# A change to a kernel

A Trainium2 kernel in Tile. Each change is traced through the code before it is run; then its result is given, and at the end why.

## The inputs

From the reference program:

~~~python
kernel_name = 'mk_conv_preact_d4_conv_nhwc128_e787d1'
~~~

The reference program's inputs, by name, type and shape:

~~~text
x: float32 [2, 128, 128, 128]
L0_conv_Wq: float32 [128, 128]
L0_conv_bq: float32 [128]
L0_conv_Wk: float32 [128, 128]
L0_conv_bk: float32 [128]
L0_conv_Wv: float32 [128, 128]
L0_conv_bv: float32 [128]
L0_conv_Wp: float32 [128, 128]
L0_conv_bp: float32 [128]
L0_conv_bias_table: float32 [2209, 4]
L1_conv_w1: float32 [128, 128, 16, 2]
L1_conv_w2: float32 [128, 128, 16, 2]
L1_conv_ff_w0: float32 [128, 512]
L1_conv_ff_b0: float32 [512]
L1_conv_ff_w1: float32 [512, 128]
L1_conv_ff_b1: float32 [128]
L1_conv_ln_g: float32 [128]
L1_conv_ln_b: float32 [128]
L2_conv_Wf: float32 [128, 128]
L2_conv_bf: float32 [128]
L2_conv_Wi: float32 [128, 128]
L2_conv_bi: float32 [128]
L2_conv_Wd: float32 [128, 128]
L2_conv_bd: float32 [128]
L2_conv_A_real: float32 [64, 7, 7]
L2_conv_A_imag: float32 [64, 7, 7]
L2_conv_B_real: float32 [64, 7, 7]
L2_conv_B_imag: float32 [64, 7, 7]
L3_conv_W_in: float32 [512, 128]
L3_conv_conv_w: float32 [256, 1, 3, 3]
L3_conv_conv_b: float32 [256]
L3_conv_x_proj_w: float32 [4, 40, 256]
L3_conv_dt_proj_w: float32 [4, 256, 8]
L3_conv_dt_proj_b: float32 [4, 256]
L3_conv_A_logs: float32 [1024, 16]
L3_conv_Ds: float32 [1024]
L3_conv_ln_w: float32 [256]
L3_conv_ln_b: float32 [256]
L3_conv_W_out: float32 [128, 256]
~~~

## The kernel

This version passes the check below. Parts that the changes do not touch are left out, as marked.

~~~python
import math
from contextlib import ExitStack, contextmanager
import numpy as np
import concourse.bass as bass
import concourse.tile as tile
from concourse import mybir
F32 = mybir.dt.float32
AF = mybir.ActivationFunctionType
ALU = mybir.AluOpType
PSUM = bass.MemoryType.PSUM
DRAM = bass.MemoryType.DRAM
P = 128
NB = 2
C = 128
HW = 128
NTOK = HW * HW
# ... lines 17 to 20 left out
class Consts:
    def __init__(self, ctx, tc, ins):
        nc = tc.nc
        pool = ctx.enter_context(tc.tile_pool(name="consts", bufs=1))
        self.ident = pool.tile([P, P], F32, name="ident")
        nc.sync.dma_start(self.ident, ins["c_ident"])
# ... lines 27 to 32 left out
def rsqrt_of(nc, out, in_, eps, mhalf):
    nc.gpsimd.tensor_scalar(out, in_, eps, None, ALU.add)
    nc.gpsimd.tensor_tensor(out, out, mhalf, ALU.pow)
def group_affine(tc, cs, small, psum, stats, scale, shift, tag, ps_tag="gn_ps"):
    nc = tc.nc
    mv = small.tile([P, 2], F32, name=f"gn_mv_{tag}", tag="gn_mv")
    nc.vector.bn_aggr(mv, stats)
    gm = psum.tile([P, 512], F32, name=f"gn_m_{tag}", tag=ps_tag)
    nc.tensor.matmul(gm[:, 0:1], cs.group, mv[:, 0:1], start=True, stop=True)
    mean = small.tile([P, 1], F32, name=f"gn_mean_{tag}", tag="gn_mean")
    nc.vector.tensor_copy(mean, gm[:, 0:1])
    dev = small.tile([P, 1], F32, name=f"gn_dev_{tag}", tag="gn_dev")
    nc.vector.tensor_tensor(dev, mv[:, 0:1], mean, ALU.subtract)
    var = small.tile([P, 1], F32, name=f"gn_var_{tag}", tag="gn_var")
    nc.vector.scalar_tensor_tensor(var, dev, dev, mv[:, 1:2], ALU.mult, ALU.add)
    gv = psum.tile([P, 512], F32, name=f"gn_v_{tag}", tag=ps_tag)
    nc.tensor.matmul(gv[:, 0:1], cs.group, var, start=True, stop=True)
    gvar = small.tile([P, 1], F32, name=f"gn_gv_{tag}", tag="gn_gv")
# ... lines 51 to 56 stand in the diff
    HP = HW + 2 * HS
    NW = HW // WS
    qscale = HD ** -0.5
# ... lines 60 to 70 stand in the diff
        wt = {}
        for k in ("q", "k", "v", "p"):
            wt[k] = w.tile([P, P], F32, name=f"w{k}T")
            nc.sync.dma_start(wt[k], ins[f"w{k}T"])
        bcol = {}
        for k in ("q", "k", "v"):
            bcol[k] = w.tile([P, 1], F32, name=f"b{k}col")
            nc.sync.dma_start(bcol[k], cols_of(ins[f"L0_conv_b{k}"], P))
        bias = w.tile([P, 2, NH, 1024], F32, name="relbias")
        tab = ins["table_rev"]
        for qt in range(2):
            for h in range(NH):
                for r in range(4):
                    ry = HS + 4 * qt + r
                    src = bass.AP(
                        tab.tensor,
                        tab.offset + h * tab.shape[1] + 736 - 31 - 47 * ry,
# ... lines 88 to 94 stand in the diff
        nc.vector.tensor_copy(bvx, bcol["v"].to_broadcast([P, P]))
        bprow = w.tile([P, P], F32, name="bprow")
        nc.sync.dma_start(bprow, rows_of(ins["L0_conv_bp"], P))
        rowps = ps_m.tile([P, 512], F32, name="rowps", tag="misc")
        nc.tensor.matmul(rowps[:, 0:P], bvx, wt["p"], start=True, stop=True)
        rowb = w.tile([P, P], F32, name="rowb")
# ... lines 101 to 110 stand in the diff
                )
# ... lines 112 to 259 stand in the diff
    with ExitStack() as ctx:
        pool = lambda name, bufs, **kw: ctx.enter_context(tc.tile_pool(name=name, bufs=bufs, **kw))
        w = pool("l1_w", 1)
        gtp = pool("l1_gt", 1)
        small = pool("l1_small", 2)
        d48 = w.tile([P, 48], F32, name="d48")
        nc.sync.dma_start(d48, ins["c_dft"])
        bd = w.tile([P, 512], F32, name="bd")
        nc.sync.dma_start(bd, ins["c_idft"])
        wsp = []
        for d in range(2):
            t = w.tile([P, 4096], F32, name=f"wsp{d}")
            nc.scalar.dma_start(t, ins[f"L1_conv_w{d + 1}"].rearrange("i o k r -> i (o k r)"))
            wsp.append(t.rearrange("i (o k r) -> i o k r", k=NM, r=2))
# ... lines 274 to 283 left out
        sc = w.tile([P, NB], F32, name="sc1")
        sh = w.tile([P, NB], F32, name="sh1")
        with tc.tile_pool(name="l1_gn_ps", bufs=1, space=PSUM) as gps:
            for b in range(NB):
                group_affine(tc, cs, small, gps, stats1[b], sc[:, b : b + 1], sh[:, b : b + 1], f"l1_{b}")
        sh0 = w.tile([P, NB], F32, name="sh1m0")
        nc.vector.tensor_scalar(sh0, sh, math.sqrt(HW), None, ALU.mult)
        for b in range(NB):
            gts = []
            with tc.tile_pool(name=f"l1_x_{b}", bufs=3) as xpool, \
                 tc.tile_pool(name=f"l1_f_{b}", bufs=2) as fpool, \
                 tc.tile_pool(name=f"l1_psa_{b}", bufs=2, space=PSUM) as psa:
                for d in range(2):
                    f = fpool.tile([P, 48, HW], F32, name=f"f_{b}_{d}", tag="f")
                    for blk in range(8):
                        n0 = blk * 16
                        xl = xpool.tile([P, 16, C], F32, name=f"xd_{b}_{d}_{blk}", tag="xd")
                        if d == 0:
                            nc.sync.dma_start(xl, x1[b, n0 : n0 + 16].rearrange("h w c -> w h c"))
                        else:
                            nc.sync.dma_start(xl, x1[b, :, n0 : n0 + 16, :])
                        for g in range(2):
                            fps = psa.tile([P, 8, 48], F32, name=f"fps_{b}_{d}_{blk}_{g}", tag="fps")
                            for j in range(8):
                                nc.tensor.matmul(
                                    fps[:, j, :], xl[:, 8 * g + j, :], d48, start=True, stop=True
                                )
                            n1 = n0 + 8 * g
                            nc.scalar.activation(
                                f[:, :, n1 : n1 + 8].rearrange("c k n -> c n k"), fps,
                                AF.Copy, scale=sc[:, b : b + 1],
                            )
                    nc.vector.tensor_scalar(f[:, 0, :], f[:, 0, :], sh0[:, b : b + 1], None, ALU.add)
                    gm = fpool.tile([P, HW, NCOMP], F32, name=f"gm_{b}_{d}", tag="gm")
                    for k in range(NM):
                        wr, wi = wsp[d][:, :, k, 0], wsp[d][:, :, k, 1]
                        fr, fi, nfi = f[:, k, :], f[:, NM + k, :], f[:, 2 * NM + k, :]
                        mps = psa.tile([P, 2, HW], F32, name=f"mps_{b}_{d}_{k}", tag="mps")
# ... lines 322 to 329 left out
                    for g in range(8):
                        tps = psa.tile([P, 4, P], F32, name=f"gtp_{b}_{d}_{g}", tag="gtps")
                        for j in range(4):
                            n0 = 4 * (4 * g + j)
                            nc.tensor.transpose(
                                tps[:, j, :], gm[:, n0 : n0 + 4, :].rearrange("o n k -> o (n k)"), cs.ident
                            )
                        if g % 2:
                            nc.vector.tensor_copy(gt[:, 4 * g : 4 * g + 4, :], tps)
                        else:
                            nc.scalar.copy(gt[:, 4 * g : 4 * g + 4, :], tps)
                    gts.append(gt)
            with tc.tile_pool(name=f"l1_acc_{b}", bufs=1) as accp, \
                 tc.tile_pool(name=f"l1_m_{b}", bufs=2) as mp, \
                 tc.tile_pool(name=f"l1_psb_{b}", bufs=2, space=PSUM) as psb, \
                 tc.tile_pool(name=f"l1_psc_{b}", bufs=1, space=PSUM) as psc:
                acc = accp.tile([P, HW, HW], F32, name=f"acc_{b}")
                for d in (1, 0):
                    for g in range(32):
                        ips = psb.tile([P, 4, HW], F32, name=f"ips_{b}_{d}_{g}", tag="ips")
# ... lines 350 to 352 left out
                        if d == 1:
                            nc.scalar.copy(
                                acc[:, :, 4 * g : 4 * g + 4].rearrange("o h w -> o w h"), ips
                            )
                        else:
                            part = acc[:, 4 * g : 4 * g + 4, :]
                            nc.vector.tensor_tensor(part, part, ips, ALU.add)
                for tb in range(32):
# ... lines 361 to 364 left out
                    src = acc[:, 4 * tb : 4 * tb + 4, :].rearrange("o h w -> o (h w)")
                    for j in range(4):
                        hps = psb.tile([P, 512], F32, name=f"hps_{t}_{j}", tag="hps")
                        nc.tensor.matmul(hps, fw0[:, j * P : (j + 1) * P], src, start=True, stop=True)
                        nc.scalar.activation(h1[:, j, :], hps, AF.Relu, bias=fb0[:, j : j + 1])
                    ops = psb.tile([P, 4, C], F32, name=f"ops1_{t}", tag="ops1")
                    for r in range(4):
                        for j in range(4):
                            nc.tensor.matmul(
                                ops[:, r, :], h1[:, j, r * P : (r + 1) * P], fw1[:, j, :],
# ... lines 375 to 378 left out
                    nc.vector.tensor_tensor(h2, ops, wide(rows["ff_b1"]), ALU.add)
                    st = mp.tile([P, 4, 6], F32, name=f"st1_{t}", tag="st1")
                    mv = mp.tile([P, 4, 2], F32, name=f"mv1_{t}", tag="mv1")
                    for r in range(4):
                        nc.vector.bn_stats(st[:, r, :], h2[:, r, :])
# ... lines 384 to 393 left out
                    xo = mp.tile([P, 4, C], F32, name=f"xo1_{t}", tag="xo1")
                    nc.vector.tensor_tensor(xo, h2, xr, ALU.add)
                    nc.sync.dma_start(x2[b, 4 * tb : 4 * tb + 4].rearrange("r w c -> w r c"), xo)
                    xps = psc.tile([P, 4, P], F32, name=f"xps1_{t}", tag="xps1")
# ... lines 398 to 400 left out
def layer2(tc, cs, ins, x2, x3, stats2, stats3):
    nc = tc.nc
    R = 4
    HC = C // 2
    with ExitStack() as ctx:
        pool = lambda name, bufs, **kw: ctx.enter_context(tc.tile_pool(name=name, bufs=bufs, **kw))
        w = pool("l2_w", 1)
        two = pool("l2_two", 2)
        ps_g = pool("l2_ps_g", 2, space=PSUM)
        ps_t = pool("l2_ps_t", 2, space=PSUM)
# ... lines 411 to 436 left out
        for b in range(NB):
            sc = two.tile([P, 1], F32, name=f"sc2_{b}", tag="sc2")
            sh = two.tile([P, 1], F32, name=f"sh2_{b}", tag="sh2")
# ... lines 440 to 451 left out
        for it in range(HW // R):
# ... lines 453 to 456 left out
            xl = full("xl")
# ... lines 458 to 467 left out
                aps = ps_t.tile([P, 2, 2 * C], F32, name=f"aps_{it}_{g}", tag="tps")
# ... lines 469 to 476 left out
            rec = two.tile([P, R, HC], F32, name=f"rec2_{it}", tag="rec2")
# ... lines 478 to 483 left out
            for g in range(2):
                tps = ps_t.tile([P, 4, P], F32, name=f"tps2_{it}_{g}", tag="tps")
# ... lines 486 to 514 left out
            nc.vector.scalar_tensor_tensor(de, de, 0.0, v, ALU.max, ALU.add)
# ... lines 516 to 523 left out
            nc.vector.tensor_tensor(v[:, :, hi], t1[:, :, hi], t2[:, :, hi], ALU.add)
# ... lines 525 to 530 left out
            for step in range(4):
# ... lines 532 to 534 left out
                nc.vector.tensor_tensor(t1, t1, t2, ALU.add)
                if step < 3:
# ... lines 537 to 539 left out
                    nc.gpsimd.tensor_tensor(tr, dm[:, :, lo], dm[:, :, hi], ALU.add)
                    both = lambda a: a.unsqueeze(2).to_broadcast([P, G, 2, HC])
                    half = lambda a: a.rearrange("p g (r c) -> p g r c", r=2)
                    nc.scalar.activation(dm, dm, AF.Square)
                    nc.vector.tensor_tensor(half(dm), half(dm), both(bc), ALU.add)
                    nc.vector.tensor_tensor(half(om), half(om), both(tr), ALU.mult)
                nc.vector.tensor_tensor(v, v, t1, ALU.add)
            xo = full("xo")
            nc.vector.tensor_tensor(xo, xl, v, ALU.add)
            for b in range(NB):
                nc.sync.dma_start(
                    x3[b, u0 : u0 + R].rearrange("r w c -> w r c"), xo[:, b * R : (b + 1) * R, :]
                )
                xps = ps_x.tile([P, 4, P], F32, name=f"xps2_{it}_{b}", tag="xps2")
                for r in range(R):
                    nc.tensor.transpose(xps[:, r, :], xo[:, b * R + r, :], cs.ident)
                nc.vector.bn_stats(stats3[b][:, it, :], xps.rearrange("p a b -> p (a b)"))
def layer3_conv(tc, cs, ins, x3, xs, xst, sc, sh):
    nc = tc.nc
    with ExitStack() as ctx:
        pool = lambda name, bufs, **kw: ctx.enter_context(tc.tile_pool(name=name, bufs=bufs, **kw))
        w = pool("l3a_w", 1)
        one = pool("l3a_one", 1)
        two = pool("l3a_two", 2)
        ps_t = pool("l3a_ps_t", 2, space=PSUM)
        ps_c = pool("l3a_ps_c", 4, space=PSUM)
# ... lines 566 to 572 left out
        for b in range(NB):
            for hg in range(4):
# ... lines 575 to 582 left out
                end = min(32 * hg + 33, HW)
                while r < end:
                    n = min(4, end - r)
                    xl = two.tile([P, 4, C], F32, name=f"x3l_{b}_{hg}_{r}", tag="x3l")
                    nc.sync.dma_start(xl[:, 0:n, :], x3[b, r : r + n].rearrange("r w c -> w r c"))
                    tps = ps_t.tile([P, 4, P], F32, name=f"x3t_{b}_{hg}_{r}", tag="x3t")
                    for j in range(n):
                        nc.tensor.transpose(tps[:, j, :], xl[:, j, :], cs.ident)
                    p0 = r - 32 * hg + 1
                    nc.vector.tensor_scalar(
                        xpad[:, p0 : p0 + n, 1:129], tps[:, 0:n, :],
                        sc[:, b : b + 1], sh[:, b : b + 1], ALU.mult, ALU.add,
                    )
                    r += n
                xw = two.tile([P, 2, 4, 32, 32], F32, name=f"xw_{b}_{hg}", tag="xw")
                for g in range(8):
                    for e in range(2):
                        cps = ps_c.tile([P, 4, HW], F32, name=f"cps_{b}_{hg}_{g}_{e}", tag="cps")
                        for tap in range(9):
                            dy, dx = tap // 3, tap % 3
                            nc.tensor.matmul(
                                cps, cw[:, tap, e * P : (e + 1) * P],
                                xpad[:, 4 * g + dy : 4 * g + dy + 4, dx : dx + HW],
                                start=(tap == 0), stop=(tap == 8),
                            )
                        for r in range(4):
                            nc.scalar.activation(
                                xw[:, e, :, 4 * g + r, :],
                                cps[:, r, :].rearrange("p (g w) -> p g w", w=32),
                                AF.Silu, bias=cb[:, e : e + 1],
                            )
                xv = one.tile([P, 2, 4, 32, 32], F32, name=f"xv_{b}_{hg}", tag="xv")
                for wg in range(4):
                    t = f"{b}_{hg}_{wg}"
                    for e in range(2):
                        nc.gpsimd.tensor_copy(
                            xv[:, e, wg], xw[:, e, wg].rearrange("p h w -> p w h")
                        )
                        nc.sync.dma_start(
                            xs[0, b, hg, wg, :, e, :], xw[:, e, wg].rearrange("p h w -> p (h w)")
# ... lines 623 to 625 left out
                        )
                    xt = two.tile([P, 8, 256], F32, name=f"xt_{t}", tag="xt")
                    for g in range(4):
                        tps = ps_t.tile([P, 2, 2, P], F32, name=f"xtps_{t}_{g}", tag="x3t")
                        for j in range(2):
                            for e in range(2):
                                h0 = 4 * (2 * g + j)
                                nc.tensor.transpose(
                                    tps[:, j, e, :],
                                    xw[:, e, wg, h0 : h0 + 4, :].rearrange("p h w -> p (h w)"),
                                    cs.ident,
                                )
                        nc.vector.tensor_copy(
# ... lines 639 to 663 stand in the diff
    with ExitStack() as ctx:
        pool = lambda name, bufs, **kw: ctx.enter_context(tc.tile_pool(name=name, bufs=bufs, **kw))
        w = pool("l3b_w", 1)
        one = pool("l3b_one", 1)
        two = pool("l3b_two", 2)
        three = pool("l3b_three", 3)
        four = pool("l3b_four", 4)
        ps_u = pool("l3b_ps_u", 3, space=PSUM)
        ps_y = pool("l3b_ps_y", 1, space=PSUM)
        ps_m = pool("l3b_ps_m", 3, space=PSUM)
        dr = pool("l3b_dr", 3, space=DRAM)
        tc.keep_in_program_order(
            nc.scalar.preload_act_table_set("natural_log_exp_and_others")
# ... lines 677 to 685 left out
        for i in range(2):
# ... lines 687 to 689 left out
            xds.append(t)
        dsk = w.tile([P, 2, 2, 2], F32, name="dsk")
        nc.sync.dma_start(dsk.rearrange("p a b c -> p (a b c)"), cols_of(ins["L3_conv_Ds"], 1024))
        nc.vector.tensor_tensor(dsk[:, 0], dsk[:, 0], dsk[:, 1], ALU.add)
        na = w.tile([P, 4, 32], F32, name="na")
        nc.sync.dma_start(na, ins["A_logs_t"])
        nc.scalar.activation(na, na, AF.Exp)
        nc.vector.tensor_scalar(na, na, -1.0, None, ALU.mult)
        parts = [
            (b, order + 2 * back, s, sub)
            for b in range(NB)
# ... lines 701 to 706 left out
        held = {}
# ... lines 708 to 712 left out
        def load_x(i):
# ... lines 714 to 717 left out
            held[i] = {"xc": xc}
        def load_u(i):
            b, k, s, sub = parts[i]
            _, (hg, wg) = place(i)
            ut = one.tile([P, 4, 256], F32, name=f"ut_{tag_of(i)}", tag="ut")
            px = xst[b, hg, wg]
            if k % 2:
                cols = px.rearrange("(h t w) d -> w h t d", h=32, w=4)
                for w4 in range(4):
                    nc.sync.dma_start(
                        ut[32 * w4 : 32 * w4 + 32], cols[w4, :, 4 * sub : 4 * sub + 4, :]
# ... lines 729 to 733 left out
            held[i]["ut"] = ut
        def project(i):
            k = parts[i][1]
            v = held[i]
            xps = ps_m.tile([P, T], F32, name=f"xdps_{tag_of(i)}", tag="misc")
            for e in range(2):
                nc.tensor.matmul(
                    xps[0:NX, :], xpw[:, k, e, :], v["xc"][:, e, :], start=(e == 0), stop=(e == 1)
                )
            v["xps"] = xps
        def projected(i):
            v = held[i]
            xd = xds[i % 2]
            nc.scalar.copy(xd[0:NX, :], v["xps"][0:NX, :])
# ... lines 748 to 750 left out
        def ranks(i):
            k = parts[i][1]
            v = held[i]
            bps = ps_m.tile([P, 4, NX], F32, name=f"btps_{tag_of(i)}", tag="misc")
            for j in range(4):
                nc.tensor.transpose(
                    bps[:, j, :], v["xd"][0:NX, j * P : (j + 1) * P], cs.ident[0:NX, 0:NX]
                )
            dps = []
            for e in range(2):
                ps = ps_m.tile([P, T], F32, name=f"dtps_{tag_of(i)}_{e}", tag="misc")
                nc.tensor.matmul(
                    ps, dtw[:, k, e * P : (e + 1) * P], v["xd"], start=True, stop=True
                )
                dps.append(ps)
            v["bps"], v["dps"] = bps, dps
        def softplus_a(i):
            v = held[i]
# ... lines 769 to 771 left out
            ae = one.tile([P, 2, T], F32, name=f"ae_{t}", tag="ae")
            dl = one.tile([P, 2, T], F32, name=f"dl_{t}", tag="dl")
# ... lines 774 to 777 left out
            nc.scalar.activation(ae, ae, AF.Exp, scale=-1.0)
            v["bt"], v["ae"], v["dl"] = bt, ae, dl
        def softplus_b(i):
            v = held[i]
            up = one.tile([P, 2, T], F32, name=f"up_{tag_of(i)}", tag="up")
            nc.vector.tensor_scalar(up, v["ae"], 1.0, None, ALU.add)
            v["up"] = up
        def softplus_c(i):
            v = held[i]
# ... lines 787 to 793 left out
        def spread(i):
            v = held[i]
            t = tag_of(i)
            nc.vector.tensor_tensor(v["dl"], v["dl"], v["ae"], ALU.subtract)
            dd = dr.tile([2, P, T], F32, name=f"dd_{t}", tag="dd")
            nc.sync.dma_start(dd.rearrange("e p t -> p e t"), v["dl"])
            db = two.tile([P, 8, T], F32, name=f"db_{t}", tag="db")
            for n in range(4):
                src = bass.AP(dd.tensor, dd.offset, [[T, 32], [32 * T, 8], [1, T]])
                nc.sync.dma_start(db[32 * n : 32 * n + 32], src)
            cb = two.tile([P, 4, T], F32, name=f"cb_{t}", tag="cb")
            cd = v["cd"]
            for n in range(4):
                src = bass.AP(cd.tensor, cd.offset + n * T, [[0, 32], [4 * T, 4], [1, T]])
                nc.sync.dma_start(cb[32 * n : 32 * n + 32], src)
            v["db"], v["cb"] = db, cb
        def turn(i):
            v = held[i]
            v["tps"] = []
            for g in range(2):
                tps = ps_m.tile([P, 2, 2, P], F32, name=f"dltps_{tag_of(i)}_{g}", tag="misc")
                for j in range(2):
                    for e in range(2):
                        p0 = (2 * g + j) * P
                        nc.tensor.transpose(tps[:, j, e, :], v["dl"][:, e, p0 : p0 + P], cs.ident)
                v["tps"].append(tps)
        def turned(i):
            v = held[i]
            du = two.tile([P, 4, 256], F32, name=f"du_{tag_of(i)}", tag="du")
            for g in range(2):
                nc.vector.tensor_tensor(
                    du[:, 2 * g : 2 * g + 2, :], v["ut"][:, 2 * g : 2 * g + 2, :],
                    v["tps"][g].rearrange("p j e d -> p j (e d)"), ALU.mult,
                )
            v["du"] = du
# ... lines 829 to 843 left out
        def unturn(i):
            v = held[i]
            v["ytps"] = []
            for g in range(2):
                tps = ps_m.tile([P, 2, 2, P], F32, name=f"ytps_{tag_of(i)}_{g}", tag="misc")
# ... lines 849 to 853 left out
        def store(i):
# ... lines 855 to 862 left out
            if k % 2 == 0:
                dst = ys[b, k].rearrange("(i j) d -> j i d", j=P)[:, i0 : i0 + 4, :]
            else:
                dst = ys[b, k].rearrange("(j i) d -> j i d", i=P)[:, i0 : i0 + 4, :]
# ... lines 867 to 872 left out
        def exponentials(g):
            i, s = divmod(g, 8)
            q, e = divmod(s, 2)
            k = parts[i][1]
            da = three.tile([P, 4, T], F32, name=f"da_{tag_of(i)}_{s}", tag="da")
            for j in range(4):
                c = 8 * q + 4 * e + j
                nc.scalar.activation(
                    da[:, j, :], held[i]["db"][:, 4 * e + j, :], AF.Exp, scale=na[:, k, c : c + 1]
                )
            held[i][("da", s)] = da
        def products(g):
            i, s = divmod(g, 8)
            q, half = divmod(s, 2)
# ... lines 887 to 904 left out
        def sums(g):
# ... lines 906 to 908 left out
            if q == 0:
                v.setdefault("yps", {})[e] = ps_y.tile(
# ... lines 911 to 918 left out
        def tiles(g):
# ... lines 920 to 930 left out
            c0 = 8 * q + 4 * e
# ... lines 932 to 946 left out
            last = hs[:, :, 0:1] if rev else hs[:, :, T - 1 : T]
# ... lines 948 to 952 left out
        slots = 8 * len(parts)
# ... lines 954 to 967 left out
def layer3_out(tc, cs, ins, x3, ys, out, sc, sh):
    nc = tc.nc
    D = 256
    with ExitStack() as ctx:
        pool = lambda name, bufs, **kw: ctx.enter_context(tc.tile_pool(name=name, bufs=bufs, **kw))
        w = pool("l3c_w", 1)
        two = pool("l3c_two", 2)
        ps = pool("l3c_ps", 2, space=PSUM)
# ... lines 976 to 984 left out
        for b in range(NB):
            for it in range(32):
                t = f"{b}_{it}"
                r0 = 4 * it
                xl = two.tile([P, 4, C], F32, name=f"xl3_{t}", tag="xl3")
# ... lines 990 to 995 left out
                tps = ps.tile([P, 4, P], F32, name=f"xt3_{t}", tag="xt3")
# ... lines 997 to 1036 left out
                ops = ps.tile([P, 4, C], F32, name=f"ops3_{t}", tag="ops3")
# ... lines 1038 to 1042 left out
                xo = two.tile([P, 4, C], F32, name=f"xo3_{t}", tag="xo3")
                nc.vector.tensor_tensor(xo, ops, xl, ALU.add)
                nc.sync.dma_start(out[b, r0 : r0 + 4].rearrange("r w c -> w r c"), xo)
def program(tc, ins, out):
    nc = tc.nc
    with ExitStack() as ctx:
        dram = ctx.enter_context(tc.tile_pool(name="scratch", bufs=1, space=DRAM))
        cs = Consts(ctx, tc, ins)
        keep = ctx.enter_context(tc.tile_pool(name="keep", bufs=1))
# ... lines 1052 to 1057 left out
        stats = {}
        for j, n in ((1, 64), (2, 32), (3, 32)):
            stats[j] = [keep.tile([P, n, 6], F32, name=f"stats{j}_{b}") for b in range(NB)]
# ... lines 1061 to 1063 left out
        sc = keep.tile([P, NB], F32, name="sc3")
        sh = keep.tile([P, NB], F32, name="sh3")
        with tc.tile_pool(name="l3_gn", bufs=2) as small, \
# ... lines 1067 to 1079 left out
    two = np.where(k == 0, 1.0, 2.0)
# ... lines 1081 to 1142 left out
~~~

## The check

Each version is built for the chip and then run in the instruction-level simulator with its race detector on. The run must end, and the outputs must be finite and agree with the reference within bounds. A version can fail by a data race, a semaphore race, a deadlock, NaN or inf, wrong values, a read of memory that it has not written, or a refusal by the build. The simulator fills memory that was never written with NaN and refuses most reads of bytes that still belong to an earlier tile. Tile gives a tile its slot at its first write; tiles of one tag take their slots in the order in which the code first writes them, while other ready work may be reordered; a deadlock over slots is found when the kernel is built.

## Change 1, to the kernel above

~~~diff
--- before.py
+++ after.py
@@ -51,6 +51,25 @@
     nc.vector.tensor_copy(gvar, gv[:, 0:1])
     rsqrt_of(nc, scale, gvar, 1e-5, cs.mhalf[:, 0:1])
     nc.vector.tensor_scalar(shift, mean, scale, -1.0, ALU.mult, ALU.mult)
+@contextmanager
+def in_order(tc):
+    cur = tc.nc.cur_bb
+    first = len(cur.bb.instructions)
+    mark = cur.bb.instructions[first - 1]
+    yield
+    assert tc.nc.cur_bb is cur
+    traced = list(cur.bb.instructions)
+    start = next(k for k in reversed(range(len(traced))) if traced[k] is mark) + 1
+    last = {}
+    for i in traced[start:]:
+        prev = last.get(i.engine)
+        if prev is not None:
+            tc.add_manual_dep(
+                i, prev.name,
+                mybir.DependencyInfo(mybir.DependencyClass.NoSync, mybir.DependencyReason.DATA),
+                reason="in_order",
+            )
+        last[i.engine] = i
 def layer0(tc, cs, ins, x, x1, stats1):
     nc = tc.nc
     NH, HD, WS, HS = 4, 32, 16, 8
@@ -60,11 +79,10 @@
     with ExitStack() as ctx:
         pool = lambda name, bufs, **kw: ctx.enter_context(tc.tile_pool(name=name, bufs=bufs, **kw))
         w = pool("l0_w", 1)
-        big = pool("l0_big", 1)
+        one = pool("l0_one", 1)
         two = pool("l0_two", 2)
         three = pool("l0_three", 3)
-        pair = pool("l0_pair", 2)
-        ps_s = pool("l0_ps_s", 2, space=PSUM)
+        ps_s = pool("l0_ps_s", 1, space=PSUM)
         ps_t = pool("l0_ps_t", 2, space=PSUM)
         ps_o = pool("l0_ps_o", 1, space=PSUM)
         ps_m = pool("l0_ps_m", 1, space=PSUM)
@@ -88,7 +106,7 @@
                         [[1, 32], [47, 32], [1, 32]],
                     )
                     p0 = 96 - 32 * r
-                    nc.sync.dma_start(
+                    nc.scalar.dma_start(
                         bias[p0 : p0 + 32, qt, h, :].rearrange("p (a b) -> p a b", b=32), src
                     )
         bvx = w.tile([P, P], F32, name="bvx")
@@ -101,10 +119,78 @@
         nc.vector.tensor_tensor(rowb, rowps[:, 0:P], bprow, ALU.add)
         def turned(a):
             return a.rearrange("p (a q) -> p a q", q=P)[:, :, ::-1]
-        def window(b, wh, ww, xp, kc):
-            t = f"{b}_{wh}_{ww}"
+        stats, affine = {}, {}
+        xs_, kc = {}, {}
+        def stats_load(b, blk):
+            if blk == 0:
+                stats[b] = one.tile([P, 32, 6], F32, name=f"st0_{b}", tag=f"st0_{b}")
+            xl = two.tile([P, 8, C], F32, name=f"xl_{b}_{blk}", tag="xl")
+            nc.sync.dma_start(xl, x[b, blk * 8 : blk * 8 + 8].rearrange("r w c -> w r c"))
+            stats[b, blk] = xl
+        def stats_group(b, blk, g, ps, tag):
+            xl = stats[b, blk]
+            tps = ps.tile([P, 4, P], F32, name=f"xt_{b}_{blk}_{g}", tag=tag)
+            for j in range(4):
+                nc.tensor.transpose(tps[:, j, :], xl[:, 4 * g + j, :], cs.ident)
+            nc.vector.bn_stats(stats[b][:, blk * 2 + g, :], tps.rearrange("p a b -> p (a b)"))
+        def normalise(b):
+            sc = one.tile([P, 1], F32, name=f"sc0_{b}", tag=f"sc0_{b}")
+            sh = one.tile([P, 1], F32, name=f"sh0_{b}", tag=f"sh0_{b}")
+            group_affine(tc, cs, two, ps_m, stats[b], sc, sh, f"l0_{b}", "misc")
+            affine[b] = (sc, sh)
+        def strip_load(b, k, half):
+            r0 = 16 * k - 8 + 8 * half
+            flip = r0 < 0 or r0 >= HW
+            if flip:
+                r0 = 1 if r0 < 0 else HW - 9
+            xl = two.tile([P, 8, C], F32, name=f"xs_{b}_{k}_{half}", tag="xl")
+            nc.sync.dma_start(xl, x[b, r0 : r0 + 8].rearrange("r w c -> w r c"))
+            if half == 0:
+                xs_[b, k] = three.tile([P, WS, HP], F32, name=f"xp_{b}_{k}", tag="xp")
+            xs_[b, k, half] = (xl, flip)
+        def strip_group(b, k, half, g, ps, tag):
+            xl, flip = xs_[b, k, half]
+            sc, sh = affine[b]
+            tps = ps.tile([P, 4, P], F32, name=f"xq_{b}_{k}_{half}_{g}", tag=tag)
+            for j in range(4):
+                r = 4 * g + j
+                nc.tensor.transpose(tps[:, j, :], xl[:, 7 - r if flip else r, :], cs.ident)
+            r = 8 * half + 4 * g
+            nc.scalar.activation(
+                xs_[b, k][:, r : r + 4, HS : HS + HW], tps, AF.Identity, bias=sh, scale=sc
+            )
+        def strip_sides(b, k):
+            xp = xs_[b, k]
+            nc.gpsimd.tensor_copy(xp[:, :, 0:HS], xp[:, :, 2 * HS : HS : -1])
+            nc.gpsimd.tensor_copy(xp[:, :, HS + HW : HP], xp[:, :, HP - 10 : HP - 18 : -1])
+        def keys(b, k, j):
+            if j == 0:
+                kc[b, k] = three.tile([P, WS, HP], F32, name=f"kc_{b}_{k}", tag="kc")
+            cols = slice(384 * j, 384 * j + 384)
+            kps = ps_m.tile([P, 512], F32, name=f"kps_{b}_{k}_{j}", tag="misc")
+            nc.tensor.matmul(
+                kps[:, 0:384], wt["k"], xs_[b, k].rearrange("p a b -> p (a b)")[:, cols],
+                start=True, stop=True,
+            )
+            nc.vector.tensor_scalar(
+                kc[b, k].rearrange("p a b -> p (a b)")[:, cols], kps[:, 0:384],
+                bcol["k"], None, ALU.add,
+            )
+        def strip_now(b, k):
+            for half in range(2):
+                strip_load(b, k, half)
+                for g in range(2):
+                    strip_group(b, k, half, g, ps_t, "tps")
+            strip_sides(b, k)
+            for j in range(6):
+                keys(b, k, j)
+        wins = [(b, wh, ww) for b in range(NB) for wh in range(NW) for ww in range(NW)]
+        held = {}
+        def residual(m):
+            b, wh, ww = wins[m]
             r0, c0 = wh * WS, ww * WS
-            xres = two.tile([P, 2, C], F32, name=f"xres_{t}", tag="xres")
+            v = held.setdefault(m, {})
+            xres = two.tile([P, 2, C], F32, name=f"xres_{m}", tag="xres")
             for qt in range(2):
                 nc.sync.dma_start(
                     xres[:, qt, :], x[b, r0 + 8 * qt : r0 + 8 * qt + 8, c0 : c0 + WS, :]
@@ -112,148 +198,277 @@
             nc.gpsimd.tensor_tensor(
                 xres, xres, rowb.unsqueeze(1).to_broadcast([P, 2, C]), ALU.add
             )
-            xw = pair.tile([P, 1024], F32, name=f"xw_{t}", tag="x4k")
-            nc.gpsimd.tensor_copy(
-                xw.rearrange("p (a b) -> p a b", b=32), xp[:, r0 : r0 + 32, c0 : c0 + 32]
-            )
-            qps = ps_m.tile([P, 512], F32, name=f"qps_{t}", tag="misc")
-            nc.tensor.matmul(
-                qps[:, 0:256], wt["q"],
-                xp[:, r0 + HS : r0 + HS + WS, c0 + HS : c0 + HS + WS], start=True, stop=True,
-            )
-            qT = two.tile([P, 256], F32, name=f"qT_{t}", tag="qT")
+            v["xres"] = xres
+        def pixels(m):
+            b, wh, ww = wins[m]
+            c0 = ww * WS
+            v = held.setdefault(m, {})
+            xw = one.tile([P, 2, 512], F32, name=f"xw_{m}", tag="xw")
+            for g in range(2):
+                nc.gpsimd.tensor_copy(
+                    xw[:, g].rearrange("p (a b) -> p a b", b=32), xs_[b, wh + g][:, :, c0 : c0 + 32]
+                )
+            v["xw"] = xw
+        def queries(m):
+            b, wh, ww = wins[m]
+            c0 = ww * WS
+            v = held.setdefault(m, {})
+            qps = ps_m.tile([P, 512], F32, name=f"qps_{m}", tag="misc")
+            for g in range(2):
+                nc.tensor.matmul(
+                    qps[:, P * g : P * g + P], wt["q"],
+                    xs_[b, wh + g][:, 8 - 8 * g : 16 - 8 * g, c0 + HS : c0 + HS + WS],
+                    start=True, stop=True,
+                )
+            qT = two.tile([P, 256], F32, name=f"qT_{m}", tag="qT")
             nc.vector.tensor_scalar(
                 turned(qT), qps[:, 0:256].rearrange("p (a q) -> p a q", q=P),
                 bcol["q"], qscale, ALU.add, ALU.mult,
             )
-            v = two.tile([P, 8, P], F32, name=f"v_{t}", tag="v")
-            for g in range(2):
-                vps = ps_m.tile([P, 512], F32, name=f"vps_{t}_{g}", tag="misc")
-                for j in range(4):
-                    k0 = (4 * g + j) * P
-                    nc.tensor.matmul(
-                        vps[:, j * P : (j + 1) * P], xw[:, k0 : k0 + P], wt["v"], start=True, stop=True
-                    )
-                nc.scalar.copy(v[:, 4 * g : 4 * g + 4, :], vps)
-            sums = two.tile([P, 2, NH], F32, name=f"sums_{t}", tag="sums")
-            out_ps = ps_o.tile([P, 256], F32, name=f"ops_{t}", tag="ops")
+            v["qT"] = qT
+        def values(m, g):
+            v = held[m]
+            if g == 0:
+                v["v"] = two.tile([P, 8, P], F32, name=f"v_{m}", tag="v")
+            vps = ps_m.tile([P, 512], F32, name=f"vps_{m}_{g}", tag="misc")
+            for j in range(4):
+                nc.tensor.matmul(
+                    vps[:, j * P : (j + 1) * P], v["xw"][:, g, j * P : (j + 1) * P], wt["v"],
+                    start=True, stop=True,
+                )
+            nc.scalar.copy(v["v"][:, 4 * g : 4 * g + 4, :], vps)
+        def scores(u, g):
+            m, qt = divmod(u, 2)
+            b, wh, ww = wins[m]
+            c0 = ww * WS
+            v = held[m]
+            v["sps", qt, g] = []
             for h in range(NH):
                 hp = slice(HD * h, HD * h + HD)
-                pT = two.tile([P, 8, 256], F32, name=f"pT_{t}_{h}", tag="pT")
-                for qt in range(2):
-                    sps = ps_s.tile([P, 1024], F32, name=f"sps_{t}_{h}_{qt}", tag="sps")
-                    for g in range(2):
-                        nc.tensor.matmul(
-                            sps[:, 512 * g : 512 * g + 512],
-                            qT[hp, qt * P : (qt + 1) * P],
-                            kc[wh + g][hp, :, c0 : c0 + 32],
-                            start=True, stop=True,
-                        )
-                    s = pair.tile([P, 1024], F32, name=f"s_{t}_{h}_{qt}", tag="s")
-                    nmax = three.tile([P, 1], F32, name=f"nm_{t}_{h}_{qt}", tag="nmax")
-                    nc.vector.tensor_tensor_reduce(
-                        s, sps, bias[:, qt, h, :], op0=ALU.add, op1=ALU.min,
-                        scale=-1.0, scalar=3.0e38, accum_out=nmax,
+                sps = ps_s.tile([P, 512], F32, name=f"sps_{u}_{g}_{h}", tag=f"sps{h}")
+                nc.tensor.matmul(
+                    sps, v["qT"][hp, qt * P : (qt + 1) * P], kc[b, wh + g][hp, :, c0 : c0 + 32],
+                    start=True, stop=True,
+                )
+                v["sps", qt, g].append(sps)
+        def biased(u, g, h):
+            m, qt = divmod(u, 2)
+            v = held[m]
+            if g == 0 and h == 0:
+                v["s", qt] = two.tile([P, NH, 1024], F32, name=f"s_{u}", tag="s")
+                v["nm", qt] = two.tile([P, 3, NH], F32, name=f"nm_{u}", tag="nm")
+                if qt == 0:
+                    v["sums"] = two.tile([P, 2, NH], F32, name=f"sums_{m}", tag="sums")
+            cols = slice(512 * g, 512 * g + 512)
+            nc.vector.tensor_tensor_reduce(
+                v["s", qt][:, h, cols], v["sps", qt, g][h], bias[:, qt, h, cols],
+                op0=ALU.add, op1=ALU.min, scale=-1.0, scalar=3.0e38,
+                accum_out=v["nm", qt][:, g, h : h + 1],
+            )
+        def exponentials(u):
+            m, qt = divmod(u, 2)
+            v = held[m]
+            s, nm = v["s", qt], v["nm", qt]
+            nc.vector.tensor_tensor(nm[:, 2, :], nm[:, 0, :], nm[:, 1, :], ALU.min)
+            for h in range(NH):
+                nc.scalar.activation(
+                    s[:, h, :], s[:, h, :], AF.Exp, bias=nm[:, 2, h : h + 1], scale=-1.0,
+                    accum_out=v["sums"][:, qt, h : h + 1],
+                )
+        def turn(u, c):
+            m, qt = divmod(u, 2)
+            h, g = divmod(c, 2)
+            v = held[m]
+            if c == 0:
+                v["pT", qt] = two.tile([P, NH, 8, P], F32, name=f"pT_{u}", tag="pT")
+            tps = ps_t.tile([P, 4, P], F32, name=f"tps_{u}_{c}", tag="tps")
+            for j in range(4):
+                k0 = (4 * g + j) * P
+                nc.tensor.transpose(tps[:, j, :], v["s", qt][:, h, k0 : k0 + P], cs.ident)
+            dst = v["pT", qt][:, h, 4 * g : 4 * g + 4, :]
+            if g == 0:
+                nc.vector.tensor_copy(dst, tps)
+            else:
+                nc.scalar.copy(dst, tps)
+        def outputs(u):
+            m, qt = divmod(u, 2)
+            v = held[m]
+            if qt == 0:
+                v["ops"] = ps_o.tile([P, 256], F32, name=f"ops_{m}", tag="ops")
+            pT = v["pT", qt]
+            for j in range(8):
+                for h in range(NH):
+                    hp = slice(HD * h, HD * h + HD)
+                    nc.tensor.matmul(
+                        v["ops"][hp, qt * P : (qt + 1) * P], v["v"][:, j, hp], pT[:, h, j, :],
+                        start=(j == 0), stop=(j == 7),
                     )
-                    nc.scalar.activation(
-                        s, s, AF.Exp, bias=nmax, scale=-1.0, accum_out=sums[:, qt, h : h + 1]
-                    )
-                    for g in range(2):
-                        tps = ps_t.tile([P, 4, P], F32, name=f"tps_{t}_{h}_{qt}_{g}", tag="tps")
-                        for j in range(4):
-                            k0 = (4 * g + j) * P
-                            nc.tensor.transpose(tps[:, j, :], s[:, k0 : k0 + P], cs.ident)
-                        dst = pT[:, 4 * g : 4 * g + 4, qt * P : (qt + 1) * P]
-                        if g == 0:
-                            nc.vector.tensor_copy(dst, tps)
-                        else:
-                            nc.scalar.copy(dst, tps)
-                for j in range(8):
-                    nc.tensor.matmul(
-                        out_ps[hp, :], v[:, j, hp], pT[:, j, :], start=(j == 0), stop=(j == 7)
-                    )
-            rec = two.tile([P, 2, NH], F32, name=f"rec_{t}", tag="rec")
-            nc.vector.reciprocal(rec, sums)
-            recx = two.tile([P, 2, P], F32, name=f"recx_{t}", tag="recx")
+        def reciprocals(m):
+            v = held[m]
+            rec = two.tile([P, 2, NH], F32, name=f"rec_{m}", tag="rec")
+            nc.vector.reciprocal(rec, v["sums"])
+            recx = two.tile([P, 2, P], F32, name=f"recx_{m}", tag="recx")
             for qt in range(2):
                 nc.gpsimd.tensor_copy(
                     recx[:, qt, :].rearrange("p (h d) -> p h d", d=HD),
                     rec[:, qt, :].unsqueeze(2).to_broadcast([P, NH, HD]),
                 )
-            rps = ps_m.tile([P, 512], F32, name=f"rps_{t}", tag="misc")
+            v["recx"] = recx
+        def spread(m):
+            v = held[m]
+            rps = ps_m.tile([P, 512], F32, name=f"rps_{m}", tag="misc")
             for qt in range(2):
                 nc.tensor.matmul(
-                    rps[:, qt * P : (qt + 1) * P], recx[:, qt, :], cs.ident, start=True, stop=True
-                )
-            rT = two.tile([P, 256], F32, name=f"rT_{t}", tag="rT")
+                    rps[:, qt * P : (qt + 1) * P], v["recx"][:, qt, :], cs.ident,
+                    start=True, stop=True,
+                )
+            rT = two.tile([P, 256], F32, name=f"rT_{m}", tag="rT")
             nc.scalar.copy(rT, rps[:, 0:256])
-            aT = two.tile([P, 256], F32, name=f"aT_{t}", tag="aT")
+            v["rT"] = rT
+        def weighted(m):
+            v = held[m]
+            aT = two.tile([P, 256], F32, name=f"aT_{m}", tag="aT")
             nc.vector.tensor_tensor(
-                turned(aT), out_ps.rearrange("p (a q) -> p a q", q=P),
-                rT.rearrange("p (a q) -> p a q", q=P), ALU.mult,
+                turned(aT), v["ops"].rearrange("p (a q) -> p a q", q=P),
+                v["rT"].rearrange("p (a q) -> p a q", q=P), ALU.mult,
             )
-            pps = ps_m.tile([P, 512], F32, name=f"pps_{t}", tag="misc")
+            v["aT"] = aT
+        def project(m):
+            b, wh, ww = wins[m]
+            r0, c0 = wh * WS, ww * WS
+            v = held[m]
+            pps = ps_m.tile([P, 512], F32, name=f"pps_{m}", tag="misc")
             for qt in range(2):
                 nc.tensor.matmul(
-                    pps[:, qt * P : (qt + 1) * P], aT[:, qt * P : (qt + 1) * P], wt["p"],
+                    pps[:, qt * P : (qt + 1) * P], v["aT"][:, qt * P : (qt + 1) * P], wt["p"],
                     start=True, stop=True,
                 )
-            xo = two.tile([P, 2, C], F32, name=f"xo_{t}", tag="xo")
+            xo = two.tile([P, 2, C], F32, name=f"xo_{m}", tag="xo")
             nc.vector.tensor_tensor(
-                xo, pps[:, 0:256].rearrange("p (a c) -> p a c", c=C), xres, ALU.add
+                xo, pps[:, 0:256].rearrange("p (a c) -> p a c", c=C), v["xres"], ALU.add
             )
             for qt in range(2):
                 nc.sync.dma_start(
                     x1[b, r0 + 8 * qt : r0 + 8 * qt + 8, c0 : c0 + WS, :], xo[:, qt, :]
                 )
-            xps = ps_m.tile([P, 512], F32, name=f"xps_{t}", tag="misc")
+            v["xo"] = xo
+        def measure(m):
+            b, wh, ww = wins[m]
+            v = held.pop(m)
+            xps = ps_m.tile([P, 512], F32, name=f"xps_{m}", tag="misc")
             for qt in range(2):
-                nc.tensor.transpose(xps[:, qt * P : (qt + 1) * P], xo[:, qt, :], cs.ident)
+                nc.tensor.transpose(xps[:, qt * P : (qt + 1) * P], v["xo"][:, qt, :], cs.ident)
             nc.vector.bn_stats(stats1[b][:, wh * NW + ww, :], xps[:, 0:256])
-        for b in range(NB):
-            xp = big.tile([P, HP, HP], F32, name=f"xp_{b}", tag="xp")
-            stats = two.tile([P, 32, 6], F32, name=f"st0_{b}", tag="st0")
+        def background(u):
+            m, qt = divmod(u, 2)
+            b, wh, ww = wins[m]
+            t = 2 * ww + qt
+            k = wh + 2
+            if k <= NW:
+                if t in (0, 2):
+                    strip_load(b, k, t // 2)
+                if 1 <= t <= 4:
+                    strip_group(b, k, (t - 1) // 2, (t - 1) % 2, ps_m, "misc")
+                if t == 5:
+                    strip_sides(b, k)
+                if 6 <= t <= 11:
+                    keys(b, k, t - 6)
+            if b + 1 < NB:
+                s = 16 * wh + t
+                if k <= NW:
+                    i = 3 * wh + t - 12
+                    if t == 11:
+                        stats_load(b + 1, 2 * wh)
+                    if t == 12:
+                        stats_load(b + 1, 2 * wh + 1)
+                    if 12 <= t:
+                        j = t - 12
+                        stats_group(b + 1, 2 * wh + j // 2, j % 2, ps_m, "misc")
+                else:
+                    if t == 0:
+                        stats_load(b + 1, 14)
+                    if t == 1:
+                        stats_load(b + 1, 15)
+                    if 1 <= t <= 4:
+                        stats_group(b + 1, 14 + (t - 1) // 2, (t - 1) % 2, ps_m, "misc")
+                    if t == 6:
+                        normalise(b + 1)
+                    if t in (6, 8):
+                        strip_load(b + 1, 0, (t - 6) // 2)
+                    if 7 <= t <= 10:
+                        strip_group(b + 1, 0, (t - 7) // 2, (t - 7) % 2, ps_m, "misc")
+                    if t == 11:
+                        strip_sides(b + 1, 0)
+                    if t >= 12:
+                        keys(b + 1, 0, t - 12)
+        slots = 2 * len(wins)
+        with in_order(tc):
             for blk in range(16):
-                xl = pair.tile([P, 8, C], F32, name=f"xl_{b}_{blk}", tag="x4k")
-                nc.sync.dma_start(xl, x[b, blk * 8 : blk * 8 + 8].rearrange("r w c -> w r c"))
+                stats_load(0, blk)
                 for g in range(2):
-                    tps = ps_t.tile([P, 4, P], F32, name=f"xt_{b}_{blk}_{g}", tag="tps")
-                    for j in range(4):
-                        nc.tensor.transpose(tps[:, j, :], xl[:, 4 * g + j, :], cs.ident)
-                    r = blk * 8 + g * 4
-                    nc.scalar.copy(xp[:, HS + r : HS + r + 4, HS : HS + HW], tps)
-                    nc.vector.bn_stats(
-                        stats[:, blk * 2 + g, :], tps.rearrange("p a b -> p (a b)")
-                    )
-            sc = two.tile([P, 1], F32, name=f"sc0_{b}", tag="sc0")
-            sh = two.tile([P, 1], F32, name=f"sh0_{b}", tag="sh0")
-            group_affine(tc, cs, two, ps_m, stats, sc, sh, f"l0_{b}", "misc")
-            for q in range(8):
-                part = xp[:, HS + 16 * q : HS + 16 * q + 16, HS : HS + HW]
-                if q % 2:
-                    nc.vector.tensor_scalar(part, part, sc, sh, ALU.mult, ALU.add)
-                else:
-                    nc.scalar.activation(part, part, AF.Identity, bias=sh, scale=sc)
-            mid = slice(HS, HS + HW)
-            nc.gpsimd.tensor_copy(xp[:, mid, 0:HS], xp[:, mid, 2 * HS : HS : -1])
-            nc.gpsimd.tensor_copy(xp[:, mid, HS + HW : HP], xp[:, mid, HP - 10 : HP - 18 : -1])
-            nc.gpsimd.tensor_copy(xp[:, 0:HS, :], xp[:, 2 * HS : HS : -1, :])
-            nc.gpsimd.tensor_copy(xp[:, HS + HW : HP, :], xp[:, HP - 10 : HP - 18 : -1, :])
-            kc = {}
-            def keys(k):
-                kc[k] = three.tile([P, WS, HP], F32, name=f"kc_{b}_{k}", tag="kc")
-                flat = kc[k].rearrange("p a b -> p (a b)")
-                src = xp[:, k * WS : (k + 1) * WS, :].rearrange("p a b -> p (a b)")
-                for j in range(6):
-                    cols = slice(384 * j, 384 * j + 384)
-                    kps = ps_m.tile([P, 512], F32, name=f"kps_{b}_{k}_{j}", tag="misc")
-                    nc.tensor.matmul(kps[:, 0:384], wt["k"], src[:, cols], start=True, stop=True)
-                    nc.vector.tensor_scalar(flat[:, cols], kps[:, 0:384], bcol["k"], None, ALU.add)
-            keys(0)
-            for wh in range(NW):
-                keys(wh + 1)
-                for ww in range(NW):
-                    window(b, wh, ww, xp, kc)
+                    stats_group(0, blk, g, ps_t, "tps")
+            normalise(0)
+            strip_now(0, 0)
+            strip_now(0, 1)
+            residual(0)
+            pixels(0)
+            queries(0)
+            values(0, 0)
+            values(0, 1)
+            for u in range(-1, slots + 3):
+                m, qt = divmod(u, 2)
+                live = 0 <= u < slots
+                ahead = 0 <= u + 1 < slots
+                if qt == 1 and ahead and (m + 1) % (NW * NW) == 0 and m >= 0:
+                    b = wins[m + 1][0]
+                    for j in (4, 5):
+                        keys(b, 0, j)
+                    strip_now(b, 1)
+                    pixels(m + 1)
+                    queries(m + 1)
+                    values(m + 1, 0)
+                    values(m + 1, 1)
+                edge = lambda n: n < len(wins) and n % (NW * NW) != 0
+                if ahead:
+                    scores(u + 1, 0)
+                if qt == 0 and m >= 1:
+                    if m - 1 < len(wins):
+                        weighted(m - 1)
+                for i in range(4):
+                    if ahead:
+                        biased(u + 1, 0, i)
+                    if live:
+                        turn(u, i)
+                if qt == 0 and 1 <= m <= len(wins):
+                    project(m - 1)
+                if qt == 1 and 0 <= m and edge(m + 1):
+                    values(m + 1, 0)
+                if ahead:
+                    scores(u + 1, 1)
+                for i in range(4):
+                    if ahead:
+                        biased(u + 1, 1, i)
+                    if live:
+                        turn(u, 4 + i)
+                if ahead:
+                    exponentials(u + 1)
+                if qt == 0 and 0 <= m < len(wins):
+                    if m + 1 < len(wins):
+                        residual(m + 1)
+                    if edge(m + 1):
+                        pixels(m + 1)
+                        queries(m + 1)
+                if qt == 1 and 0 <= m < len(wins):
+                    reciprocals(m)
+                    spread(m)
+                if live:
+                    outputs(u)
+                if qt == 0 and 1 <= m <= len(wins):
+                    measure(m - 1)
+                if qt == 1 and 0 <= m and edge(m + 1):
+                    values(m + 1, 1)
+                if live:
+                    background(u)
 def layer1(tc, cs, ins, x1, x2, stats1, stats2):
     nc = tc.nc
     NM, NCOMP, HID = 16, 32, 512
@@ -639,25 +854,6 @@
                             xt[:, 2 * g : 2 * g + 2, :], tps.rearrange("p j e d -> p j (e d)")
                         )
                     nc.sync.dma_start(xst[b, hg, wg].rearrange("(t p) d -> p t d", p=P), xt)
-@contextmanager
-def in_order(tc):
-    cur = tc.nc.cur_bb
-    first = len(cur.bb.instructions)
-    mark = cur.bb.instructions[first - 1]
-    yield
-    assert tc.nc.cur_bb is cur
-    traced = list(cur.bb.instructions)
-    start = next(k for k in reversed(range(len(traced))) if traced[k] is mark) + 1
-    last = {}
-    for i in traced[start:]:
-        prev = last.get(i.engine)
-        if prev is not None:
-            tc.add_manual_dep(
-                i, prev.name,
-                mybir.DependencyInfo(mybir.DependencyClass.NoSync, mybir.DependencyReason.DATA),
-                reason="in_order",
-            )
-        last[i.engine] = i
 def layer3_scan(tc, cs, ins, xs, xst, ys):
     nc = tc.nc
     NS, DR, NX, T = 16, 8, 40, 512
~~~

### Trace

1. Hunks in order.
 - `in_order` moves above `layer0`, unchanged.
 - Pools: `big` and `pair` go, `one` (1 buffer) arrives, and `ps_s` drops to 1 buffer.
 - The bias loads move from `nc.sync` to `nc.scalar`.
 - The whole-image `xp` becomes strips: tags `xl` (two), `xp` and `kc` (three), with helpers `stats_load` through `strip_now`.
 - `window` is split into stages `residual` … `measure`. PSUM tags are `sps0`–`sps3`, `tps`, `ops`, `misc`; SBUF tags are `xw`, `s`, `nm`, `sums`, `pT` and others.
 - `background` spreads strip and statistics work over slots, and a software-pipelined loop over `u` runs inside `in_order(tc)`.
 - The old copy of `in_order` is deleted.

2. PSUM. `sps0..3` take 4 banks, `tps` 2, `ops` 1, `misc` 1: 8 of 8. Each `sps{h}` is `[P, 512]` F32, which is 2 KiB. The four row tiles of `scores` (`qT[hp, …]`, K=32) each write their own bank, so no two row tiles meet in one bank.

3. Accumulation in `ops`. Does interleaving four heads over `j` break a group? Each head writes `v["ops"][hp, …]`, a separate 32-partition quadrant. The Trainium skill's PSUM page states that `first_mm` clears the bank's bits only in the quadrants written, without touching data. The `qt == 1` groups start after the `qt == 0` groups have ended, so the clear loses nothing.

4. SBUF total. Bias is 2·4·1024·4 = 32 KiB. `s` is 16 KiB ×2, `pT` 16 KiB ×2, `xl` 4 KiB ×2, `v` 4 KiB ×2, `xw` 4 KiB. `xp` and `kc` are 9216 B ×3 each, about 54 KiB. With the five 1 KiB pairs and the weights, this comes to about 185 KiB, plus the statistics and constants. It is not near 208 KiB, apart from constants whose lines are left out.

5. Slots under `in_order`. Could program order per engine deadlock? It cannot if every access of tile i precedes, in the code, the first write of the tile that reuses its slot.
 - `misc`: each user reads its tile right after writing it (`kps`, `qps`, `vps`, `rps`, `pps`, `xps`, the strip and statistics groups). `group_affine` copies `gm` before the write of `gv`.
 - `sps{h}`: `scores(u+1, 0)`, four `biased`, `scores(u+1, 1)`, four `biased`. Each bank is read before it is rewritten.
 - `ops`: `outputs(2m)` and `outputs(2m+1)`; `weighted(m)` at u=2m+2 stands above `outputs(2m+2)`.
 - `s`: `s_{u+1}` reuses `s_{u-1}`, last read by `turn` in trip u−1.
 - `xw`: `pixels(m+1)` at u=2m, `values` at u=2m+1, next `pixels` at u=2m+2.
 - `xres`: `project(m-1)` precedes `residual(m+1)` within trip 2m.
 - `xl` in a row: loads at t=0, 2, 11, 12; last reads at t=2, 4, 13, 15. Two buffers suffice.

6. Reflection. Strip 0 half 0 has `r0 = -8`, so rows 1..8 are loaded and `7 - r` puts image row 8 in padded row 0. The removed `xp[:, 2 * HS : HS : -1, :]` gave padded row 16, also image row 8. Strip 8 half 1 loads rows 119..126, and padded row 136 gets row 126, as before.

7. First trips. u=-1 gives m=-1, qt=1; `m >= 0` blocks the edge block; `scores(0, 0)` runs on `kc[0,0]` and `kc[0,1]`. Both had all six `keys` from `strip_now(0, 0)` and `strip_now(0, 1)`. u=0 then makes `scores(1, ·)`, `turn(0, ·)`, `pixels(1)`, `outputs(0)`: every `held` entry has been created.

8. A middle row: wh=3, k=5. Loads are at t=0 and 2, groups at t=1..4, sides at t=5, `keys` at t=6..11. The first `scores` needing strip 5 belong to wh=4, issued at t=15 of this row, after all six pieces. `xp` and `kc` for k=5 reuse k=2, last needed in row wh=2.

9. Change of image. For b=0, wh=7 gives k=9, so the `else` branch applies. Statistics end at t=4, `normalise(1)` is at t=6, strip 0 groups at t=7..10, sides at t=11. Then `if t >= 12: keys(b + 1, 0, t - 12)` gives j=0, 1, 2, 3 at t=12, 13, 14, 15. Pieces 4 and 5 come from the edge block, `for j in (4, 5): keys(b, 0, j)`. Are all six written before the first `scores` of image 1?

10. In which trip does the edge block run? It needs qt=1 and (m+1) % 64 == 0, so m=63 and u=127. For m=63, ww=7 and t = 2·7+1 = 15. Thus t=15 is this same trip. The order inside u=127 is:
 - top: `keys(1, 0, 4)`, `keys(1, 0, 5)`, `strip_now(1, 1)`, `pixels(64)`, `queries(64)`, `values`;
 - then `scores(128, 0)`, and later `scores(128, 1)`;
 - last of all: `background(127)`, which makes `keys(1, 0, 3)`.

11. What does `scores(128, 0)` read? Window 64 is (1, 0, 0), so it reads `kc[1, 0][hp, :, 0 : 32]`, all 16 rows. Piece 3 covers flat columns 1152..1535. With HP=144 that is rows 8, 9 and columns 0..95 of row 10. Columns 0..31 of rows 8, 9, 10 are therefore read by all four heads before anything has written them in this tile.

12. Does something close it? Does an earlier `keys` cover those columns? j=2 ends at 1151 and j=4 starts at 1536; no other line writes `kc[1, 0]`. Could the scheduler move piece 3 forward? The dependency follows traced order, so the later write is a write after that read; `in_order` also chains its matmul behind the `scores` matmuls on the TensorEngine. The read always comes first.

13. What lies there? `kc` has 3 slots, and `kc_1_0` is the tenth tile of the tag, so it takes the slot of `kc_0_6`. Its rows 8..10 still hold keys of image 0's strip 6, bytes that belong to an earlier tile.

14. Remaining places. The tail: u=255 makes `spread(127)`; u=256 makes `weighted(127)`, `project(127)` and `measure(127)`; later trips are empty. For b=1, `b + 1 < NB` is false, so no out-of-range image is loaded.

15. Weighing. Slots, banks, accumulation and reflection close. One fault stands: at u=127, `scores(128, 0)` reads piece 3 of `kc[1, 0]` before `background(127)` writes it. It is certain on every schedule. The simulator should refuse the read of stale bytes at that matmul, before wrong values can reach an output.

Verdict before the run: it reads memory that it has not written, or goes out of bounds (chance of passing: 3 in 100).

### Result

The version read memory that it had not written, or went out of bounds.

~~~text
RuntimeError: Attempt to read data for sbuf tensor kc_1_0_18301 (id: 1119) accessed memory that's potentially conflicting with
  - kc_0_6_10622 (line 168, 
~~~

## Trying a fix

Step 15 found it: the refused tensor `kc_1_0_18301` (id 1119) is `kc[1, 0]`, whose piece 3 is still unwritten, and the conflicting `kc_0_6_10622` (its line 168) is the slot's earlier tile from step 13. The message is cut after that. Piece 3 must precede `scores(128, 0)`.

~~~diff
--- before.py
+++ after.py
@@ -400,5 +400,5 @@
                     if t == 11:
                         strip_sides(b + 1, 0)
-                    if t >= 12:
+                    if 12 <= t <= 14:
                         keys(b + 1, 0, t - 12)
         slots = 2 * len(wins)
@@ -422,5 +422,5 @@
                 if qt == 1 and ahead and (m + 1) % (NW * NW) == 0 and m >= 0:
                     b = wins[m + 1][0]
-                    for j in (4, 5):
+                    for j in (3, 4, 5):
                         keys(b, 0, j)
                     strip_now(b, 1)
~~~

Pieces 0 to 2 come from trips 124 to 126 and pieces 3 to 5 from the top of trip 127, so all 2304 columns exist before `scores(128, 0)`. No tile or slot is added, and each `misc` tile is still read before the next is written. `xp` and `kc` of strip 1 reuse strip 7, last needed by trip 126. The remaining risk is a second fault in image 1 that the early stop hid. Chance of passing: 90 in 100.

The patched version passed the check.

The run confirms that with pieces 3, 4 and 5 of `keys` at the image change the check passes, and it shows no second fault; the patched version was not run on a chip. The patch cures the fault, since all six pieces now precede `scores(128, 0)`. It gives up only the background place of piece 3, which joins the undivided work at the change. The two hunks were tested together, neither alone.

## Why change 1 failed

The rule that decides the case comes from the code and the check: every byte a matmul reads must be written to that tile earlier in traced order, because a write traced later is ordered behind the read and cannot supply it. A chip would be harmed, since the first half of window 64's queries would be scored in part, at rows 8 to 10 of the strip, with keys of the other image. The kernel before the change ran all six pieces of `keys(0)` ahead of any window of the same image.

The trace in hindsight. Steps 9 to 13 decided it and hold. Step 4's "five 1 KiB pairs" is false: `xres`, `qT`, `recx`, `rT`, `aT` and `xo` make six. Step 7's "`scores(0, 0)` runs on `kc[0,0]` and `kc[0,1]`" is false: with g=0 it reads `kc[0, 0]`, and `scores(0, 1)` reads `kc[0, 1]`. Neither bears on the outcome. Step 4's total also rested on left-out constants. The failing run settles that this version built, so space and slot order held. The patched version's run supports the closed steps on accumulation, reflection and the tail in the simulator.

To carry over. When a prologue is spread over pipeline slots and finished at a boundary, list every piece with its trip and its place inside that trip, and compare the last piece with the first read there, which the pipeline may issue one trip ahead.
